# A change to a kernel

A Trainium2 kernel in raw Bass. Each change is traced through the code before it is run; then its result is given, and at the end why.

## The inputs

The reference program's inputs, by name, type and shape:

~~~text
L0_attn_x: float32 [2, 4096, 256]
L0_attn_ln1_w: float32 [256]
L0_attn_ln1_b: float32 [256]
L0_attn_Wqk: float32 [64, 256]
L0_attn_bqk: float32 [64]
L0_attn_Wv: float32 [512, 256]
L0_attn_bv: float32 [512]
L0_attn_Wg: float32 [512, 256]
L0_attn_bg: float32 [512]
L0_attn_Wo: float32 [256, 512]
L0_attn_bo: float32 [256]
L0_attn_ln2_w: float32 [256]
L0_attn_ln2_b: float32 [256]
L0_attn_gamma: float32 [4, 64]
L0_attn_beta: float32 [4, 64]
L0_attn_pos_emb: float32 [65]
L0_ffn_wg: float32 [32, 256]
L0_ffn_w1: float32 [32, 256, 256]
L0_ffn_w2: float32 [32, 256, 256]
L0_ffn_w3: float32 [32, 256, 256]
L0_ffn_sw1: float32 [256, 256]
L0_ffn_sw2: float32 [256, 256]
L0_ffn_sw3: float32 [256, 256]
~~~

## The kernel

This version passes the check below. Parts that the changes do not touch are left out, as marked.

~~~python
import concourse.bass as bass
from concourse import mybir
from contextlib import ExitStack
P = 128
EPS = 1e-5
def build_program(nc, x, wqk_t, wv_t, wg_t, wo_t, ln1_w, ln1_b, bqk, bg, bv, bo, ln2_w, ln2_b,
                  gamma, beta, pos_emb, rope, consts, token_ids, route_t, w1, w2, w3, sw1, sw2, sw3, out):
    F32, F32R, I32, U32, BF16 = (mybir.dt.float32, mybir.dt.float32r, mybir.dt.int32,
                                 mybir.dt.uint32, mybir.dt.bfloat16)
    ALU, ACT = mybir.AluOpType, mybir.ActivationFunctionType
    AX = mybir.AxisListType.X
    NT, D = x.shape
    NBATCH = 2
    S = NT // NBATCH
    H = wv_t.shape[1]
# ... lines 16 to 19 left out
    NB = S // BLK
    KD, KH = D // P, H // P
# ... lines 22 to 26 left out
    CH = 2
    NCH = ST // CH
# ... lines 29 to 39 left out
    NC, N0 = NT // (CH * P), NT // (CH * P)
# ... lines 41 to 44 left out
    xf_d = dram("xf_d", [NT, D], F32)
# ... lines 46 to 49 left out
    with ctx:
# ... lines 51 to 65 left out
        NRB = 3
        dsti = [sb(f"dsti{i}", [P, TB * TOPK], I32) for i in range(NRB)]
# ... lines 68 to 79 left out
        wo = sb("wo", [P, KH, D], F32, cA)
# ... lines 81 to 86 left out
        gb = sb("gb", [P, KH], F32, cA)
# ... lines 88 to 102 left out
        gbi = sb("gbi", [P, KH], F32, c0)
# ... lines 104 to 127 left out
        og = sb("og", [P, KH, BLK], F32, c2)
# ... lines 129 to 154 left out
        GC = 4
        xs = [sb(f"xs{i}", [P, CH, D], F32, c3) for i in range(GC)]
        ez = [sb(f"ez{i}", [P, CH, D], F32, c3) for i in range(GC)]
        eh = [sb(f"eh{i}", [P, KD, CH * P], F32R, c3) for i in range(2)]
        el = [sb(f"el{i}", [P, KD, CH * P], F32R, c3) for i in range(2)]
        sa = [sb(f"sa{i}", [P, KD, CH * P], F32, c3) for i in range(2)]
        hf = [sb(f"hf{i}", [P, KD, CH * P], F32, c3) for i in range(2)]
        hh = [sb(f"hh{i}", [P, KD, CH * P], F32R, c3) for i in range(2)]
        hl = [sb(f"hl{i}", [P, KD, CH * P], F32R, c3) for i in range(2)]
        blank = sb("blank", [P, ST, ROW], F32, c3)
        xg = [sb(f"xg{i}", [P, CH, ROW], F32, c3) for i in range(NXB)]
        sx = [sb(f"sx{i}", [P, CH, 2], I32, c3) for i in range(NXB)]
        eo = [sb(f"eo{i}", [P, CH, D], F32, c3) for i in range(NXB)]
        NF = NT // BLK
        x2r = sb("x2r", [P, NF, TB, D], F32, c3)
        yt = [sb(f"yt{i}", [P, TB, D], F32, c3) for i in range(GC)]
# ... lines 171 to 178 left out
        ph = {n: sem(f"ph_{n}") for n in ("sp", "act", "dve", "pe", "pool")}
# ... lines 180 to 190 left out
        st_xf, st_row = [sem(f"st_xf{i}") for i in range(NRB)], [sem(f"st_row{i}") for i in range(NRB)]
# ... lines 192 to 198 left out
        p_g, p_lo, p_wo, p_xt, p_lg, p_cs = (sem(n) for n in ("p_g", "p_lo", "p_wo", "p_xt", "p_lg", "p_cs"))
# ... lines 200 to 205 left out
        p_et, p_up, p_dn = sem("p_et"), sem("p_up"), sem("p_dn")
        ld_c, st_z, ld_y = ([sem(f"{n}{i}") for i in range(GC)] for n in ("ld_c", "st_z", "ld_y"))
# ... lines 208 to 231 left out
                pass_b(b)
                meet(eng, name, b * 2 + 3)
        LAG = 4
        TAIL = ((4, 4, 4, 4), (3, 3, 3, 3))
        NTAIL = tuple(sum(t) for t in TAIL)
        def shared_of(b, m):
            i = m - NB
            first = sum(NTAIL[:b]) + sum(TAIL[b][:i])
            return list(range(first, first + TAIL[b][i])) if i >= 0 else []
        def last_shared(b):
            return sum(NTAIL[:b + 1]) - 1
        def blocks_b(b, body):
            for b_m in range(NB + LAG):
                on = [0 <= b_m - s < NB for s in range(LAG + 1)] + [b_m + 2 < NB]
                body(b * NB + b_m, b_m, on)
        def blocks_a(b, body):
            for m in range(NB):
                body(b * NB + m, m, m > 0, min(2, NB - 1 - m))
        def cols(m):
            return bass.ds(m * BLK, BLK)
        @block.sync
        def _(sp):
            sp.dma_start(pe_row[:, :], pos_emb.partition_broadcast(G64)).then_inc(s_pos, 16)
            for dst_, src in (
                (l1w[:, :], ln1_w), (l1b[:, :], ln1_b),
                (wraw[:, 0], wv_t.rearrange("(k p) n -> p k n", p=P)),
                (wraw[:, 1], wg_t.rearrange("(k p) n -> p k n", p=P)),
                (gbi[:, :], bg), (vb[:, :], bv.partition_broadcast(P)), (ob[:, :], bo.partition_broadcast(P)),
                (cst[:, :], consts),
            ):
                sp.dma_start(dst_, src).then_inc(s_load, 16)
            sp.wait_ge(s_ext, 5)
            W = 2 * G64 - 1
            sp.dma_start(toep_d[0:G64 * W].rearrange("(a c) -> a c", c=W), ext[:, 0:W]).then_inc(s_toep, 16)
            sp.wait_ge(s_toep, 16)
            src = toep_d[G64 - 1:G64 - 1 + G64 * (W - 1)].rearrange("(a c) -> a c", c=W - 1)[:, 0:G64]
            for q in range(2):
                sp.dma_start(toep[q * G64:(q + 1) * G64, q * G64:(q + 1) * G64], src).then_inc(s_tl, 16)
            meet(sp, "sp", 1)
            def rows_at(t, g):
                return t[g * BLK:(g + 1) * BLK, :].rearrange("(t p) d -> p t d", p=P)
            def load_x(dst_, g, done):
                sp.dma_start(dst_[:, :, :], rows_at(x, g)).then_inc(done, 16)
            def pass_a(b):
                def next_x(g):
                    sp.wait_ge(g_xn, g)
                    load_x(xa, g, ld_x)
                def store_parts(g):
                    sp.wait_ge(a_xh, g * KD + KD)
                    sp.dma_start(xh_d[g, :, :].bitcast(F32), xh[:, :, :].bitcast(F32)).then_inc(st_xh, 16)
                    sp.wait_ge(d_xl, g * KD + KD)
                    sp.dma_start(xl_d[g, :, :].bitcast(F32), xl[:, :, :].bitcast(F32)).then_inc(st_xl, 16)
                load_x(xa, b * NB, ld_x)
                next_x(b * NB + 1)
                store_parts(b * NB)
                def body(g, m, has_prev, ahead):
                    if ahead >= 2:
                        next_x(g + 2)
                    if ahead >= 1:
                        store_parts(g + 1)
                blocks_a(b, body)
                for s in (st_xh, st_xl):
                    sp.wait_ge(s, (b + 1) * (16 * NB))
                settled(sp)
            def load_w(parts):
                for j, w in enumerate(parts):
                    sp.dma_start(wld[:, j], w.rearrange("(k p) n -> p k n", p=P)).then_inc(ld_w, 16)
            def load_c(n):
                sp.dma_start(xs[n % GC][:, :, :], xf_d[n * CH * P:(n + 1) * CH * P, :].rearrange("(p t) d -> p t d", t=CH)) \
                  .then_inc(ld_c[n % GC], 16)
            def store_z(n):
                sp.wait_ge(a_eo, n + 1)
                sp.dma_start(y_d[n * CH * P:(n + 1) * CH * P, :].rearrange("(p t) d -> p t d", t=CH), ez[n % GC][:, :, :]) \
                  .then_inc(st_z[n % GC], 16)
            def pass_b(b):
                load_x(xb, b * NB, ld_xb)
                sp.dma_start(w2b[:, :], ln2_w.partition_broadcast(P)).then_inc(ld_w2, 16)
                sp.dma_start(b2b[:, :], ln2_b.partition_broadcast(P)).then_inc(ld_w2, 16)
                def body(g, m, on):
                    if on[3]:
# ... lines 312 to 334 stand in the diff
                store_z(last_shared(b))
                sp.wait_ge(st_x2, (b + 1) * (16 * NB))
                for q in range(NRB):
                    sp.wait_ge(st_xf[q], 16 * len(range(q, (b + 1) * NB, NRB)))
                if b + 1 < NBATCH:
                    for q in range(GC):
                        sp.wait_ge(st_z[q], 16 * len(range(q, NTAIL[0], GC)))
                settled(sp)
            attention(sp, "sp", pass_a, pass_b)
            for n in range(sum(NTAIL), NC):
                load_c(n)
            load_w((w1[0], w3[0], w2[0]))
            def load_g(e, c, buf):
                if c % NCH == 0:
                    sp.wait_ge(st_fill[e % (FILLS + 1)], e // (FILLS + 1) * 16 + 16)
                slots = xe_d[e * CAP:(e + 1) * CAP, :].rearrange("(p s) r -> p s r", p=P)
                s0 = (c % NCH) * CH
                sp.dma_start(xg[buf][:, :, :], slots[:, s0:s0 + CH, :]).then_inc(ld_xg[buf], 16)
            for c in range(NXB):
                load_g(0, c, c)
            for n in range(sum(NTAIL), NC):
                store_z(n)
            def pair(i, first, last):
                sp.dma_start(x2r[:, i:i + 1, :, :], x2_d[i * BLK:(i + 1) * BLK, :].rearrange("(p o t) d -> p o t d", o=1, t=TB)) \
                  .then_inc(ld_r, 16)
                for c in range(2 * NCH):
                    e = i * 2 + c // NCH
                    if c % NCH == 0 and not (last and c >= NCH):
                        sp.wait_ge(d_wl, e + 3)
                        load_w((w1[e + 1, :, :], w3[e + 1, :, :], w2[e + 1, :, :]))
                    if not (last and c >= NCH):
                        sp.wait_ge(p_et, i * (2 * NCH) + (N0 + c + 1))
                        sp.wait_ge(d_sx, i * (2 * NCH) + (c + 1))
                        load_g(e + 1, c % NCH, c % NXB)
            pair(0, True, False)
            for i in range(1, E // 2 - 1):
                pair(i, False, False)
            pair(E // 2 - 1, False, True)
            def load_y(n):
                sp.dma_start(yt[n % GC][:, :, :], y_d[n * BLK:(n + 1) * BLK, :].rearrange("(p t) d -> p t d", t=TB)) \
                  .then_inc(ld_y[n % GC], 16)
            for buf in range(NXB):
                sp.wait_ge(st_eo[buf], E * NCH // NXB * 16 * CH)
            for n in range(GC):
                load_y(n)
            for n in range(NF):
                sp.wait_ge(g_out, n + 1)
                sp.dma_start(out[n * BLK:(n + 1) * BLK, :].rearrange("(p t) d -> p t d", t=TB), yout[n % 2][:, :, :]) \
                  .then_inc(st_out[n % 2], 16)
                if n + GC < NF:
                    load_y(n + GC)
            for q in range(2):
                sp.wait_ge(st_out[q], 16 * NF // 2)
        @block.gpsimd
        def _(pool):
            nc.gpsimd.memset(zero[:, :], 0.0).then_inc(s_zero, 1)
            meet(pool, "pool", 1)
            def scatter(g, half):
                q, HJ = g % NRB, TB * TOPK // 2
                if half == 0:
                    pool.wait_ge(d_rec, g + 1)
                    settled(pool)
                for j in range(half * HJ, (half + 1) * HJ):
                    pool.indirect_dma_start(
                        xe_d, bass.IndirectOffsetOnAxis(ap=dsti[q][:, j:j + 1], axis=0), rowb[q][:, j // TOPK, :], None,
                        bounds_check=NSLOT - 1, oob_is_err=False).then_inc(st_row[q], 16)
            def load_parts(g):
                pool.dma_start(xh[:, :, :], xh_d[g, :, :]).then_inc(ld_xh, 16)
                pool.dma_start(xl[:, :, :], xl_d[g, :, :]).then_inc(ld_xh, 16)
            def pass_a(b):
                def normalise(g, has_prev):
                    pool.wait_ge(d_rs, g + 1)
                    if has_prev:
                        pool.wait_ge(p_x, g * KD)
                    settled(pool)
                    for t in range(TB):
                        ins = nc.gpsimd.tensor_scalar(xn[:, t, :], xa[:, t, :], rs_a[:, t:t + 1], nm_a[:, t:t + 1],
                                                      ALU.mult, ALU.add)
                    ins.then_inc(g_xn, 1)
                def heads(g, has_prev):
# ... lines 415 to 426 left out
                def body(g, m, has_prev, ahead):
                    if ahead >= 1:
# ... lines 429 to 438 left out
            def pass_b(b):
                def next_parts(g):
                    pool.wait_ge(p_g, g * KH)
# ... lines 442 to 460 left out
                if b + 1 < NBATCH:
                    for q in (0, 2):
                        pool.wait_ge(st_row[q], 16 * TB * TOPK * len(range(q, (b + 1) * NB - 1, NRB)))
# ... lines 464 to 476 left out
            for q in range(NRB):
                pool.wait_ge(st_row[q], 16 * TB * TOPK * len(range(q, NBLK, NRB)))
# ... lines 479 to 485 left out
            def put(c, i, first):
                buf = c % NXB
                if first and c == 0:
                    for q in range(GC):
                        pool.wait_ge(st_z[q], 16 * NC // GC)
                elif c % NCH == 0:
                    for q in range(NXB):
                        pool.wait_ge(st_eo[q], (i * 2 + c // NCH) * (16 * CH))
                pool.wait_ge(a_eo, i * (2 * NCH) + (N0 + c + 1))
                for t in range(CH):
# ... lines 496 to 507 left out
            for n in range(NF):
# ... lines 509 to 512 left out
                nc.gpsimd.tensor_tensor(yout[n % 2][:, :, :], yt[n % GC][:, :, :], x2r[:, n, :, :], ALU.add).then_inc(g_out, 1)
        @block.scalar
        def _(act):
            for dst_, src in (
                (qraw[:, :, :], wqk_t.rearrange("(k p) n -> p k n", p=P)), (qb[:, :], bqk.partition_broadcast(P)),
                (wr[:, :, :], route_t.rearrange("(k p) n -> p k n", p=P)),
                (wo[:, :, :], wo_t.rearrange("(k p) n -> p k n", p=P)),
                (gam[:, :], gamma.partition_broadcast(P)), (bet[:, :], beta.partition_broadcast(P)),
                (cos[:, :, :], rope[0]), (sin[:, :, :], rope[1]), (tok_id[:, :], token_ids),
            ):
                act.dma_start(dst_, src).then_inc(s_loada, 16)
            for j, w in enumerate((wvh, wgh)):
                act.wait_ge(s_dve, 10 + 2 * j)
                nc.scalar.activation(w[:, :, :], wscl[:, :, :], ACT.Copy).then_inc(s_act, 1)
            act.wait_ge(s_dve, 17)
            nc.scalar.activation(vbh[:, :], vb[:, :], ACT.Copy).then_inc(s_act, 1)
            nc.scalar.activation(obh[:, :], ob[:, :], ACT.Copy).then_inc(s_act, 1)
            meet(act, "act", 1)
            def pass_a(b):
                def sqrt_x(g):
                    act.wait_ge(d_stat, g + 1)
                    nc.scalar.activation(sd_a[:, :], mv_a[:, :, 1], ACT.Sqrt, bias=eps[:, 1:2], scale=1.0 + EPS) \
                        .then_inc(a_sd, 1)
                def x_high(g, first):
                    for k in range(KD):
                        act.wait_ge(p_x, g * KD + (k + 1))
                        ins = nc.scalar.activation(xta[:, k, :], bank[k][:, :], ACT.Copy)
                    ins.then_inc(a_xt, 1)
                    if not first:
                        act.wait_ge(st_xh, g * 16)
                    for k in range(KD):
                        nc.scalar.activation(xh[:, k, :], bank[k][:, :], ACT.Copy).then_inc(a_xh, 1)
                def silu_u(g, first):
                    act.wait_ge(p_u, g + 1)
                    if not first:
                        act.wait_ge(g_gam, g)
                    nc.scalar.activation(u[:, :, :], bank[2][:, 0:TB * QK].rearrange("p (t d) -> p t d", t=TB),
                                         ACT.Silu).then_inc(a_u, 1)
                sqrt_x(b * NB)
                x_high(b * NB, True)
                silu_u(b * NB, True)
                sqrt_x(b * NB + 1)
                def body(g, m, has_prev, ahead):
                    for t in range(TB):
                        act.wait_ge(p_v, g * TB + (t + 1))
                        if t == 0 and has_prev:
                            act.wait_ge(p_kv, g * TB)
                        nc.scalar.activation(vt[:, m * TB + t, :], bank[t % 2][:, :], ACT.Silu).then_inc(a_v, 1)
                        act.wait_ge(a_v, g * TB + (t + 1))
                        nc.scalar.activation(vh[:, t, :], vt[:, m * TB + t, :], ACT.Copy).then_inc(a_vh, 1)
                        if t == 1:
                            act.wait_ge(d_head, g + 1)
                            nc.scalar.activation(pb[:, :, 0:QK], hr[:, :, 3, :], ACT.Copy).then_inc(a_pbh, 1)
                    act.wait_ge(p_ta, g + 1)
                    nc.scalar.activation(lq[QK:2 * QK, cols(m)], bank[3][QK:2 * QK, :], ACT.Copy).then_inc(a_ta, 1)
                    if ahead >= 1:
                        x_high(g + 1, False)
                        silu_u(g + 1, False)
                    if ahead >= 2:
                        sqrt_x(g + 2)
                blocks_a(b, body)
                act.wait_ge(p_kv, (b + 1) * (NB * TB))
                nc.scalar.activation(kv_lo[:, :], bank[7][QK:2 * QK, :], ACT.Copy).then_inc(a_kvl, 1)
                act.wait_ge(d_kvs, b + 1)
                nc.scalar.activation(kvd[0:QK, :], kv_sum[:, :], ACT.Copy, scale=1.0 / S).then_inc(a_kvd, 1)
                nc.scalar.activation(kvd[QK:2 * QK, :], kv_sum[:, :], ACT.Copy, scale=1.0 / S).then_inc(a_kvd, 1)
            def split_w(e, q):
                act.wait_ge(ld_w, e * 48 + 48)
                for j in range(3):
                    nc.scalar.activation(wh[q][:, j], wld[:, j], ACT.Copy).then_inc(a_wh, 1)
            def e_high(n, q, bk):
                act.wait_ge(p_et, n + 1)
                nc.scalar.activation(eh[q][:, :, :], bank[bk][:, :].rearrange("p (k n) -> p k n", k=KD), ACT.Copy) \
                    .then_inc(a_eh, 1)
            def silu(n, q, bk):
                act.wait_ge(p_up, n + 1)
                nc.scalar.activation(sa[q][:, :, :], bank[bk][:, :].rearrange("p (k n) -> p k n", k=KD), ACT.Silu) \
                    .then_inc(a_sa, 1)
            def h_high(n, q):
                act.wait_ge(d_hf, n + 1)
                nc.scalar.activation(hh[q][:, :, :], hf[q][:, :, :], ACT.Copy).then_inc(a_hh, 1)
            def plain(n, bk):
                act.wait_ge(p_dn, n + 1)
                if n >= GC:
# ... lines 597 to 605 stand in the diff
                    plain(n - 1, 3)
            def pass_b(b):
                def gates(g, c, has_prev):
                    act.wait_ge(p_g, g * KH + (c + 1))
                    if c >= 2 or has_prev:
                        act.wait_ge(d_og, g * KH + (c - 1))
                    nc.scalar.activation(gsb[c % 2][:, :], bank[c % 2][:, :], ACT.Silu, bias=gb[:, c:c + 1]).then_inc(a_gs, 1)
                def norm(dst_, src, rs, nm, first, done):
                    for t in range(TB):
                        ins = nc.scalar.activation(dst_[:, t, 0:D], src(t), ACT.Identity,
                                                   bias=nm[:, first + t:first + t + 1], scale=rs[:, first + t:first + t + 1])
                    ins.then_inc(done, 1)
                def roots(g, on):
                    if on[1]:
                        act.wait_ge(d_st1, g)
                    elif on[3]:
                        act.wait_ge(d_st3, g - 2)
                    nc.scalar.activation(sd_b[:, :], mv_b[:, :, 1], ACT.Sqrt, bias=eps[:, 0:1]).then_inc(a_root, 1)
                def turn(g, has_prev):
                    if has_prev:
                        act.wait_ge(p_lg, g)
                    for k in range(KD):
                        act.wait_ge(p_xt, g * KD + (k + 1))
                        nc.scalar.activation(xft[:, k, :], bank[6 + k][:, :], ACT.Copy).then_inc(a_xft, 1)
                def expo(g):
                    act.wait_ge(d_lg, g + 1)
                    nc.scalar.activation(pr[:, :, :], lg[:, :, :], ACT.Exp).then_inc(a_exp, 1)
                def body(g, m, on):
                    if on[0]:
                        for c in range(KH):
                            gates(g, c, on[1])
                    if on[4]:
                        expo(g - 4)
# ... lines 639 to 644 stand in the diff
                        roots(g, on)
                        act.wait_ge(d_inv, g + b * 2)
                    if on[3]:
                        q, ago = (g - 3) % NRB, (g - 3) // NRB
                        if ago > 0:
                            act.wait_ge(st_xf[q], ago * 16)
                            act.wait_ge(st_row[q], ago * (16 * TB * TOPK))
                            act.wait_ge(p_xt, (g - 5) * KD)
                        norm(rowb[q], lambda t: x2b[:, t, :], rs_b, nm_b, 2 * TB, a_n3)
                    if on[2]:
                        if on[3]:
                            act.wait_ge(d_x2, g - 2)
                        norm(yn, lambda t: yb[:, t, :], rs_b, nm_b, TB, a_n2)
                    if on[1]:
                        if on[2]:
                            act.wait_ge(a_n2, g - 1)
                        norm(yb, lambda t: yo[:, t, :], rs_b, nm_b, 0, a_n1)
                    if on[3]:
                        turn(g - 3, on[4])
                    if on[0]:
                        if on[1]:
                            act.wait_ge(a_n1, g)
                        for h in range(2):
                            act.wait_ge(p_wo, g * 2 + (h + 1))
                            nc.scalar.activation(yo[:, 2 * h:2 * h + 2, :],
                                                 bank[4 + h][:, :].rearrange("p (t d) -> p t d", t=2), ACT.Copy) \
                                .then_inc(a_yo, 1)
                    for n in shared_of(b, m)[2:]:
                        shared(n, b)
                blocks_b(b, body)
                plain(last_shared(b), 3)
            attention(act, "act", pass_a, pass_b)
            def weighted(c, i, first):
                buf, n = c % NXB, i * (2 * NCH) + c
                act.wait_ge(p_dn, n + (N0 + 1))
                act.wait_ge(d_sx, n + 1)
                if not (first and c < NXB):
                    act.wait_ge(st_eo[buf], (i * 2 + c // NXB) * (16 * CH))
                for t in range(CH):
                    ins = nc.scalar.activation(eo[buf][:, t, :], bank[6 + c % 2][:, t * D:(t + 1) * D], ACT.Copy,
                                               scale=sx[buf][:, t, 1:2].bitcast(F32))
                ins.then_inc(a_eo, 1)
            e_high(sum(NTAIL), 0, 0)
            for n in range(sum(NTAIL), NC):
                e_high(n + 1, (n + 1) % 2, (n + 1) % 2)
                silu(n, n % 2, 2 + n % 2)
                h_high(n, n % 2)
                if n > sum(NTAIL):
                    plain(n - 1, 6 + (n - 1) % 2)
                else:
                    split_w(2, 1)
            def pair(i, first, last):
                for c in range(2 * NCH):
                    n = i * (2 * NCH) + c + N0
                    if not (last and c == 2 * NCH - 1):
                        e_high(n + 1, (c + 1) % 2, (c + 1) % 2)
                    silu(n, c % 2, 2 + c % 2)
                    h_high(n, c % 2)
                    if c > 0:
                        weighted(c - 1, i, first)
                    elif first:
                        plain(NC - 1, 6 + (NC - 1) % 2)
                    else:
                        weighted(2 * NCH - 1, i - 1, False)
                    if c % NCH == 2 and not (last and c >= NCH):
                        split_w(i * 2 + (c // NCH + 3), c // NCH)
            pair(0, True, False)
            for i in range(1, E // 2 - 1):
                pair(i, False, False)
            pair(E // 2 - 1, False, True)
            weighted(2 * NCH - 1, E // 2 - 1, False)
            for n in range(NF):
                q = n % 2
                act.wait_ge(d_cst, n + 1)
                nc.scalar.activation(sd_c[q][:, :], mv_c[q][:, :, 1], ACT.Sqrt, bias=eps[:, 0:1]).then_inc(a_csd, 1)
                act.wait_ge(d_crs, n + 1)
                for t in range(TB):
                    ins = nc.scalar.activation(yt[n % GC][:, t, :], yt[n % GC][:, t, :], ACT.Identity,
                                               bias=nm_c[q][:, t:t + 1], scale=rs_c[q][:, t:t + 1])
                ins.then_inc(a_cn, 1)
        @block.vector
        def _(dve):
# ... lines 727 to 759 left out
            own.step(nc.vector.tensor_tensor(gb[:, :], bank[1][:, 0:KH], gbi[:, :], ALU.add))
# ... lines 761 to 790 left out
            def pass_a(b):
# ... lines 792 to 850 left out
                def body(g, m, has_prev, ahead):
# ... lines 852 to 858 left out
                    if ahead >= 2:
# ... lines 860 to 862 left out
                    if ahead >= 1:
                        x_low(g + 1, False)
                    if ahead >= 2:
# ... lines 866 to 890 left out
            def shared(n, b):
                if n < last_shared(b):
# ... lines 893 to 895 left out
            def pass_b(b):
                nc.vector.memset(mv_b[:, :, :], 0.0)
                def gated(g, c, m, has_prev):
                    dve.wait_ge(p_lo, g * KH + (c + 1))
                    dve.wait_ge(a_gs, g * KH + (c + 1))
# ... lines 901 to 940 left out
                def weights(g):
                    own_ = Own(dve, o_wt, g * 5)
                    q = g % NRB
                    if g >= NRB:
                        dve.wait_ge(st_row[q], (g // NRB) * (16 * TB * TOPK))
# ... lines 946 to 960 left out
                def slots(g):
                    own_ = Own(dve, o_fin, g * 5)
                    q = g % NRB
# ... lines 964 to 1009 left out
                def body(g, m, on):
# ... lines 1011 to 1015 left out
                    if m == NB:
                        split_w(b, 0)
                        e_low(shared_of(b, m)[0], shared_of(b, m)[0] % 2, 0)
# ... lines 1019 to 1027 left out
                    for n in shared_of(b, m)[:1]:
# ... lines 1029 to 1037 left out
                    for n in shared_of(b, m)[1:2]:
# ... lines 1039 to 1046 left out
                    for n in shared_of(b, m)[2:3]:
# ... lines 1048 to 1056 left out
                    for n in shared_of(b, m)[3:]:
# ... lines 1058 to 1067 left out
            def records(c, i, first):
                buf, n = c % NXB, i * (2 * NCH) + c
                dve.wait_ge(ld_xg[buf], (i * 2 + c // NXB) * 16 + 16)
                if not (first and c < NXB):
                    dve.wait_ge(st_eo[buf], (i * 2 + c // NXB) * (16 * CH))
# ... lines 1073 to 1089 left out
            for n in range(NF):
                q = n % 2
                dve.wait_ge(ld_y[n % GC], 16 * (n // GC) + 16)
                if n >= 2:
                    dve.wait_ge(a_cn, n - 1)
                stats(Own(dve, o_c, n), lambda t: yt[n % GC][:, t, :], st_c[q], mv_c[q], TB, d_cst)
# ... lines 1096 to 1098 left out
        def _(pe):
# ... lines 1100 to 1102 left out
            for c in range(KH):
# ... lines 1104 to 1117 left out
            def pass_a(b):
# ... lines 1119 to 1149 left out
                def body(g, m, has_prev, ahead):
# ... lines 1151 to 1173 left out
                    if ahead >= 1:
# ... lines 1175 to 1177 left out
                    if ahead >= 1:
# ... lines 1179 to 1181 left out
            def turn_e(n, bk, src, arrived):
                arrived()
                for k in range(KD):
                    for t in range(CH):
                        ins = nc.tensor.transpose(bank[bk][:, (k * CH + t) * P:(k * CH + t + 1) * P],
                                                  src[:, t, k * P:(k + 1) * P], ident)
                ins.then_inc(p_et, 1)
            def up(n, q, wq, bks, first):
# ... lines 1190 to 1192 left out
                for j in range(2):
                    for c in range(KD):
                        for k in range(KD):
                            ins = three(bank[bks[j]][:, c * CH * P:(c + 1) * CH * P],
# ... lines 1197 to 1199 left out
            def down(n, q, wq, bk, free):
                pe.wait_ge(d_hl, n + 1)
                free()
                for t in range(CH):
# ... lines 1204 to 1208 left out
            def shared_in(n):
                pe.wait_ge(ld_c[n % GC], n // GC * 16 + 16)
            def shared(n, b):
                first, q = shared_of(b, NB)[0], n % 2
# ... lines 1213 to 1215 left out
                if n < last_shared(b):
                    turn_e(n + 1, 0, xs[(n + 1) % GC], arrived)
# ... lines 1218 to 1224 left out
            def pass_b(b):
                def mix(g, c, m, has_prev):
                    if c == 0:
                        pe.wait_ge(ld_xh, g * 32 + 32)
                    if has_prev or c >= 2:
                        pe.wait_ge(a_gs, g * KH + (c - 1))
# ... lines 1231 to 1234 left out
                    if has_prev or c >= 2:
                        pe.wait_ge(d_og, g * KH + (c - 1))
# ... lines 1237 to 1245 left out
                    ins.then_inc(p_lo, 1)
                def turn_xf(g, has_prev):
# ... lines 1248 to 1252 left out
                    for k in range(KD):
                        for t in range(TB):
                            ins = nc.tensor.transpose(bank[6 + k][:, t * P:(t + 1) * P],
                                                      rowb[g % NRB][:, t, k * P:(k + 1) * P], ident)
# ... lines 1257 to 1264 left out
                def wo_(g, h, has_prev):
                    pe.wait_ge(d_og, g * KH + KH)
                    if has_prev:
                        pe.wait_ge(a_yo, g * 2)
                    for t in (2 * h, 2 * h + 1):
                        dst_ = bank[4 + h][:, (t % 2) * D:(t % 2 + 1) * D]
                        nc.tensor.matmul(dst_, ones_r[:, :], ob_r[:, :], start=True, stop=False)
                        for k in range(KH):
                            ins = nc.tensor.matmul(dst_, og[:, k, t * P:(t + 1) * P], wo[:, k, :], start=False,
                                                   stop=(k == KH - 1))
# ... lines 1275 to 1293 left out
                def body(g, m, on):
# ... lines 1295 to 1298 left out
                    if m == NB:
                        n = shared_of(b, m)[0]
                        turn_e(n, 0, xs[n % GC], lambda: shared_in(n))
                    for n in shared_of(b, m)[:2]:
                        shared(n, b)
                    if on[0]:
                        for c in range(1, KH):
# ... lines 1306 to 1310 left out
                    for n in shared_of(b, m)[2:3]:
# ... lines 1312 to 1314 left out
                    for n in shared_of(b, m)[3:]:
                        shared(n, b)
                blocks_b(b, body)
                n = last_shared(b)
                down(n, n % 2, 0, 3, lambda: pe.wait_ge(a_eo, n))
            attention(pe, "pe", pass_a, pass_b)
            def turn_c(n):
                def arrived():
                    pe.wait_ge(ld_c[n % GC], n // GC * 16 + 16)
                    if n >= 2:
                        pe.wait_ge(d_el, n - 1)
                turn_e(n, n % 2, xs[n % GC], arrived)
# ... lines 1327 to 1359 left out
def kernel(L0_attn_x, L0_attn_ln1_w, L0_attn_ln1_b, L0_attn_Wqk, L0_attn_bqk, L0_attn_Wv, L0_attn_bv, L0_attn_Wg,
# ... lines 1361 to 1376 left out
    before = (p[:, None] < p[None, :]).astype(np.float32)
# ... lines 1378 to 1387 left out
    arrays = {
# ... lines 1389 to 1400 left out
        "sw1": rows(L0_ffn_sw1), "sw2": rows(L0_ffn_sw2), "sw3": rows(L0_ffn_sw3),
# ... lines 1402 to 1409 left out
~~~

## The check

Each version is built for the chip and then run in the instruction-level simulator with its race detector on. The run must end, and the outputs must be finite and agree with the reference within bounds. A version can fail by a data race, a semaphore race, a deadlock, NaN or inf, wrong values, a read of memory that it has not written, or a refusal by the build. The simulator fills memory that was never written with NaN and refuses most reads of bytes that still belong to an earlier tile.

## Change 1, to the kernel above

~~~diff
--- before.py
+++ after.py
@@ -312,23 +312,19 @@
                         sp.wait_ge(a_n3, g - 2)
                         q = (g - 3) % NRB
                         sp.dma_start(rows_at(xf_d, g - 3), rowb[q][:, :, 0:D]).then_inc(st_xf[q], 16)
+                    if m == NB - 1:
+                        sp.wait_ge(p_lo, (b + 1) * (NB * KH))
+                        for n in range(shared_of(b, NB)[0], shared_of(b, NB)[0] + GC):
+                            sp.wait_ge(st_xf[n // 2 % NRB], 16 * (n // 2 // NRB + 1))
+                            if n == shared_of(b, NB)[0] + 1:
+                                load_w((sw1, sw3, sw2))
+                            load_c(n)
                     if on[2]:
                         sp.wait_ge(d_x2, g - 1)
                         sp.dma_start(rows_at(x2_d, g - 2), x2b[:, :, :]).then_inc(st_x2, 16)
                         if on[1]:
                             load_x(xb, g - 1, ld_xb)
-                    if m == NB - 1:
-                        sp.wait_ge(p_lo, (b + 1) * (NB * KH))
-                        load_w((sw1, sw3, sw2))
-                        for n in range(shared_of(b, NB)[0], shared_of(b, NB)[0] + GC):
-                            sp.wait_ge(st_xf[n // 2 % NRB], 16 * (n // 2 // NRB + 1))
-                            load_c(n)
                     for n in shared_of(b, m):
-                        ahead = n + GC
-                        if ahead <= last_shared(b):
-                            sp.wait_ge(p_et, n + 1)
-                            sp.wait_ge(st_xf[ahead // 2 % NRB], 16 * (ahead // 2 // NRB + 1))
-                            load_c(ahead)
                         if n > shared_of(b, NB)[0]:
                             store_z(n - 1)
                 blocks_b(b, body)
@@ -597,9 +593,16 @@
                     act.wait_ge(st_z[n % GC], n // GC * 16)
                 nc.scalar.activation(ez[n % GC][:, :, :], bank[bk][:, :].rearrange("p (t d) -> p t d", t=CH), ACT.Copy) \
                     .then_inc(a_eo, 1)
+            def refill(n, b):
+                ahead = n + GC
+                if ahead <= last_shared(b):
+                    act.wait_ge(st_xf[ahead // 2 % NRB], 16 * (ahead // 2 // NRB + 1))
+                    act.dma_start(xs[n % GC][:, :, :], xf_d[ahead * CH * P:(ahead + 1) * CH * P, :]
+                                  .rearrange("(p t) d -> p t d", t=CH)).then_inc(ld_c[n % GC], 16)
             def shared(n, b):
                 if n < last_shared(b):
                     e_high(n + 1, (n + 1) % 2, 0)
+                    refill(n + 1, b)
                 silu(n, n % 2, 1 + 3 * (n % 2))
                 h_high(n, n % 2)
                 if n > shared_of(b, NB)[0]:
@@ -639,6 +642,7 @@
                     if m == NB:
                         split_w(b, 0)
                         e_high(shared_of(b, m)[0], shared_of(b, m)[0] % 2, 0)
+                        refill(shared_of(b, m)[0], b)
                     for n in shared_of(b, m)[:2]:
                         shared(n, b)
                     if on[1] or on[2] or on[3]:
~~~

### Trace

1. The diff in order.
 - SP `body`: at `m == NB - 1` the block with the `p_lo` wait, the four `load_c` and `load_w((sw1, sw3, sw2))` moves ahead of the x2 store and `load_x(xb, g-1)`. `load_w` now follows the first `load_c`. It touches xs, wld, ld_c, ld_w, st_xf.
 - SP `body`: in `for n in shared_of(b, m)` the refill of xs by `load_c(ahead)`, with its waits on p_et and st_xf, goes away.
 - ACT: new `refill(n, b)` waits on st_xf and issues the same load on the ACT queue, incrementing `ld_c[n % GC]`.
 - ACT `shared`: `refill(n + 1, b)` follows `e_high(n + 1, ...)`.
 - ACT `body`: at `m == NB`, `refill` of the first chunk follows its `e_high`.

2. Sizes. `n // 2` maps a chunk to a block, and a chunk is CH*P = 256 rows, so BLK is 512 and TB is 4. NT = 2*NB*512 and NC = NT/256 = 4*NB. TAIL gives NTAIL = (16, 12). Batch 0 handles chunks 0..15, which lie in blocks 0..7, so NB is at least 8. After attention `for n in range(sum(NTAIL), NC): load_c(n)` fills four xs buffers with no wait between loads, so NC - 28 is at most 4. Hence NB = 8 and NC = 32. The tail ticks of batch 0 are m = 8..11 with chunks 0-3, 4-7, 8-11, 12-15.

3. Can the moved SP block hang at m = 7? It waits `p_lo >= 8*KH`, meaning that block 7's mixing on PE is done. SP now issues the x2 store of block 5 and the load of xb for block 6 only afterwards. The printed waits of PE `mix` are on ld_xh, a_gs and d_og. ACT's `gates` wait on p_g and d_og. The xb load of block 6 feeds x2 of block 6, whose count `d_x2 >= g-1` belongs to tick 8. The DVE body lines between are left out, but the SP indexing shows that tick 7 needs xb of block 5, issued in tick 6. No cycle is seen here. The st_xf waits in that block for n = 0..3 ask st_xf[0] and st_xf[1] for 16, blocks 0 and 1, stored at ticks 3 and 4. In batch 1, n = 16..19 asks st_xf[2] >= 48 and st_xf[0] >= 64, blocks 8 and 9, also long stored.

4. Does `load_w` after the first `load_c` alter a count? ld_w still gains 48 per call, and `split_w(b, 0)` waits b*48+48. The p_lo wait still precedes both loads, so any reuse of memory that rested on p_lo is kept. The dropped preceding `d_x2` wait protected x2b and xb, and it still precedes their own DMAs.

5. Is xs overwritten too early by the ACT DMA? The reader is PE `turn_e`, which increments p_et. `e_high(n)` has `act.wait_ge(p_et, n + 1)`, and `refill(n)` comes next on the same sequencer, so chunk n has been read before the DMA goes out. The load of chunk n into xs[n%4] landed earlier, because PE waited on ld_c. This closes. A DMA from ACT between HBM and SBUF, with no cast, is a legal HWDGE transfer per the Trainium skill's "DMA: Bandwidth & Descriptors".

6. Two issuers now increment ld_c. On ld_c[0] in batch 0, chunk 0 comes from SP, chunks 4, 8 and 12 from ACT. Each next load waits for p_et of the previous chunk, which itself waited for the full count, so one load is in flight per semaphore. SP's chunk 16 follows chunk 12 by the end-of-pass waits (`store_z(last_shared(b))` on a_eo) and `meet`. Final totals remain n//4*16+16.

7. Can ACT wait for a store that depends on ACT's own later work? The store of block g-3 in SP is behind `sp.wait_ge(a_n3, g - 2)`. ACT increments a_n3 in its `body` under `on[3]`, after `for n in shared_of(b, m)[:2]`. So at tick m the first two shared chunks run before a_n3 of block m-3. Walk batch 0:
 - m = 8: refill(0), refill(1) and refill(2) run before the norms, with ahead = 4, 5, 6 in blocks 2, 2, 3. These were stored at ticks 5 and 6. After the norms, refill(3) and refill(4) ask for blocks 3 and 4, stored by tick 7.
 - m = 9: shared(4) gives refill(5), ahead 9, block 4. shared(5) gives refill(6), ahead 10, block 5, `st_xf[2] >= 32`. SP stored block 5 at the head of tick 8 on a_n3 >= 6, which ACT gave in tick 8. After the norms, refill(7) asks for block 5, and refill(8), ahead 12, asks for block 6, `st_xf[0] >= 48`. SP's tick 9 store waits a_n3 >= 7, already given in tick 9. Good.

8. m = 10, before the norms: shared(8) gives refill(9), ahead 13, block 6, satisfied. shared(9) runs e_high(10) and refill(10): ahead = 14, at most last_shared(0) = 15, so the guard passes. Block is 14//2 = 7; 7 % 3 = 1, 7//3+1 = 3, so ACT waits `st_xf[1] >= 48`. The stores on st_xf[1] are blocks 1, 4 and 7. Blocks 1 and 4 give 32.

9. Who stores block 7? SP at m = 10, g = 10, after `sp.wait_ge(a_n3, 8)`. ACT has incremented a_n3 for blocks 0..6 only, seven times. The eighth is `norm(rowb[q], ...)` of block g-3 = 7 in tick 10, which lies behind the ACT queue's wait in refill(10). ACT waits for SP's store; SP waits for ACT's norm. No other increment of st_xf[1] is printed.

10. Did the old order have this cycle? SP waited for st_xf[1] in its own tick 10 loop, after issuing its own store of block 7, while ACT was free to run shared(9) and the norm. The cycle is new. Batch 1 would have reached refill(23), ahead 27, block 13, stored at tick 8, but the run never gets there.

11. Weighing: the xs reuse, the shared ld_c and the moved SP block close on the printed lines. The cycle between ACT's `st_xf[1] >= 48` and SP's `a_n3 >= 8` in batch 0, tick 10, depends on no timing. The forecast is a deadlock there, with nothing earlier found to fail.

Verdict before the run: it deadlocks (chance of passing: 3 in 100).

### Result

The version deadlocked.

~~~text
DeadlockException: Deadlock detected!
simulate(): machine quiescent with 17 timeline(s) still parked — deadlock:
  core 0 I-14509: parked on SemWait { wait: SyncWait { sync_type: semaphore, id: 169, ant_name: Some("a_n3"), wait_mode: sem_ge_imm, wait_value: Some(8), wait_reg: None }, receive_overhead_ns: 12 }
  core 0 I-1554: parked on SemWait { wait: SyncWait { sync_type: semaphore, id: 182, ant_name: Some("d_rec"), wait_mode: sem_ge_imm, wait_value: Some(7), wait_reg: None }, receive_overhead_ns: 8 }
  core 0 I-195: parked on SemWait { wait: SyncWait { sync_type: semaphore, id: 169, ant_name: Some("a_n3"), wait_mode: sem_ge_imm, wait_value: Some(8), wait_reg: None }, receive_overhead_ns: 0 }
  core 0 I-4408: parked on SemWait { wait: SyncWait { sync_type: semaphore, id: 159, ant_name: Some("st_xf1"), wait_mode: sem_ge_imm, wait_value: Some(48), wait_reg: None }, receive_overhead_ns: 4 }
  core 0 I-8693: parked on SemWait { wait: SyncWait { sync_type: semaphore, id: 218, ant_name: Some("a_sa"), wait_mode: sem_ge_imm, wait_value: Some(10), wait_reg: None }, receive_overhead_ns: 7 }
[cut]
~~~

## Trying a fix

Steps 8 and 9 found this fault: the wait on `st_xf1` for 48 is ACT's in `refill(10)`, and `a_n3` for 8 is SP's before block 7's store. The message is cut. A repair must put the tick's early refills behind its norms.

~~~diff
--- before.py
+++ after.py
@@ -603,5 +603,4 @@
                 if n < last_shared(b):
                     e_high(n + 1, (n + 1) % 2, 0)
-                    refill(n + 1, b)
                 silu(n, n % 2, 1 + 3 * (n % 2))
                 h_high(n, n % 2)
@@ -674,6 +673,9 @@
                                                  bank[4 + h][:, :].rearrange("p (t d) -> p t d", t=2), ACT.Copy) \
                                 .then_inc(a_yo, 1)
+                    for n in shared_of(b, m)[:2]:
+                        refill(n + 1, b)
                     for n in shared_of(b, m)[2:]:
                         shared(n, b)
+                        refill(n + 1, b)
                 blocks_b(b, body)
                 plain(last_shared(b), 3)
~~~

In tick 10 ACT now raises `a_n3` to 8 before it waits for block 7's store, so SP can proceed. Each refill still follows its `e_high`, and each chunk is still requested before the tick whose `turn_e` needs it. The new risk is a later store's `st_xf` increment beside a deferred wait; the norm's own `st_xf` wait orders that after the counted one. Left-out lines or a hidden race in batch 1 remain possible; a pass is likely. Chance of passing: 86 in 100.

The patched version passed the check.

The run confirms that the cycle is cured; the patched version was not run on a chip. The patch adds more order than needed: of the refills, only `refill(10)` waited for a store that needed a later norm of ACT, so "must" is too wide. Every refill that stood in `shared` now comes later in ACT's order. "before the tick" fails for chunk 4, requested and needed by `turn_e` in tick 8. The printed lines show no second such cycle.

## Why change 1 failed

The rule is code order: an in-order queue must not wait for what cannot happen without its own later instruction. Before the change SP issued both the store of the block and the reload of `xs`, so only SP stood waiting, and ACT could go on to the norm that the store needed.

A chip would hang as well (not run): both waits are real, and the Trainium skill's "Debugging Trainium Hangs" names unsatisfiable waits as a cause of hangs.

The trace in hindsight. The forecast was right. Steps 8 and 9 decided it, and step 7 supplied the placement of the first two chunks before the norms. Step 3 rested partly on left-out DVE lines. The failing run's tick 10 position and the pass of the patched version, which keeps the moved SP block, settle in the simulator that this block does not hang. The same pass supports steps 5 and 6 on the overwrite of `xs` and the two issuers of `ld_c`, including batch 1, which the failing run never reached.

To carry over. When a wait for another queue's work moves onto a different queue, check for each tick whether that work needs an instruction that the queue now waiting issues later; walk every tick, since here chunks up to 8 passed and only chunk 9's look-ahead of one closed the cycle.
